# A change to a kernel

A Trainium2 kernel in raw Bass. Each change is traced through the code before it is run; then its result is given, and at the end why.

## The inputs

From the reference program:

~~~python
kernel_name = 'mk_macaron_d2_jaxref_r4_c1d1af'
~~~

The reference program's inputs, by name, type and shape:

~~~text
L0_attn_x: float32 [8, 1024, 256]
L0_attn_Wqkv_w: float32 [768, 256]
L0_attn_Wqkv_b: float32 [768]
L0_attn_out_w: float32 [256, 256]
L0_attn_out_b: float32 [256]
L0_attn_gamma_raw: float32 [16]
L0_ffn_w_gate: float32 [704, 256]
L0_ffn_w_up: float32 [704, 256]
L0_ffn_w_down: float32 [256, 704]
L1_attn_w_q: float32 [256, 256]
L1_attn_w_k: float32 [256, 256]
L1_attn_w_v: float32 [256, 256]
L1_attn_w_o: float32 [256, 256]
L1_attn_gate: float32 [16]
L1_attn_memories: float32 [4, 16, 16, 16]
L1_attn_memory_norms: float32 [4, 16, 16]
L1_ffn_W1: float32 [1024, 256]
L1_ffn_b1: float32 [1024]
L1_ffn_W2: float32 [256, 1024]
L1_ffn_b2: float32 [256]
~~~

## The kernel

This version passes the check below. Parts that the changes do not touch are left out, as marked.

~~~python
from contextlib import ExitStack
import concourse.bass as bass
from concourse import mybir
P = 128
D = 256
NT = 64
NS = 16
NF = 704
NG = 2 * NF
FF = 1024
EPS_LN = 1e-5
EPS_A = 1e-6
# ... lines 13 to 20 left out
def macaron(nc, x, wgu, wd, wqkv, bqkv, bv, wo0, bo0, gam, w1, b1, w2, b2, aw, awo, gate, mem, mnorm, cst, out):
    pwd = nc.dram_tensor("pw_scratch", [16, 256], F32, kind="Internal").ap()
    top = ExitStack()
    with top:
        def sb(stack, name, shape, dt=F32):
            return stack.enter_context(nc.sbuf_tensor(name, shape, dt))
        def sem(name):
            return top.enter_context(nc.semaphore("s_" + name))
        PSA = top.enter_context(nc.psum_tensor("ps", [P, 4096], F32))
        PS = [PSA[:, 512 * i:512 * i + 512] for i in range(8)]
        s3 = lambda a: a.rearrange("p (b i) -> p b i", i=16)
        cast16 = lambda a, n: a.rearrange("p (b o) -> p b o", o=1).broadcast_to([P, n, 16])
        def packed(v, a0, n):
            f = v[:, 2 * a0:2 * (a0 + n), :]
            return bass.AP(tensor=f.tensor, offset=f.offset, ap=[list(f.ap[0]), [64, n], [48, 2], [1, 16]])
# ... lines 36 to 42 left out
        bd = sb(top, "bd", [P, P])
        par = sb(top, "par", [P, 2])
# ... lines 45 to 68 left out
        sc = [sb(f0, f"fsc{i}", [P, 44]) for i in range(3)]
# ... lines 70 to 75 left out
        a0 = ExitStack()
        a0WH = sb(a0, "a0wh", [P, 2, 768], R32)
        a0WL = sb(a0, "a0wl", [P, 2, 768], R32)
        a0WO = sb(a0, "a0wo", [P, 2, D])
        bq = sb(a0, "a0bq", [P, 4])
        bm = sb(a0, "a0bm", [P, 4])
        bvt = sb(a0, "a0bv", [P, D])
        bot = sb(a0, "a0bo", [P, D])
# ... lines 84 to 99 stand in the diff
        lay1 = top.enter_context(ExitStack())
        W1T = sb(lay1, "W1T", [P, 2, FF], R32)
        W2T = sb(lay1, "W2T", [P, 8, D], R32)
        B1 = sb(lay1, "B1", [P, 8])
        B2 = sb(lay1, "B2", [P, D])
# ... lines 105 to 148 left out
        s_xd = sem("xd")
# ... lines 150 to 166 left out
        def spread(pool, S, i):
            F = 16 * S + i
            b = F % 2
            pool.wait_ge(s_ag, F + 1)
            pool.tensor_scalar(ve[b][:, :], mv[b][:, :, 1], EPS_LN, None, ALU.add).then_inc(s_ve, 1)
            pool.wait_ge(s_ve, F + 1)
            pool.tensor_tensor(rs[b][:, :], ve[b][:, :], nhalf[:, :], ALU.pow).then_inc(s_rs, 1)
            pool.wait_ge(s_rs, F + 1)
            pool.tensor_tensor(nb[b][:, :], mv[b][:, :, 0], rs[b][:, :], ALU.mult).then_inc(s_nb, 1)
            pool.wait_ge(s_nb, 2 * F + 1)
            pool.tensor_scalar(nb[b][:, :], nb[b][:, :], -1.0, None, ALU.mult).then_inc(s_nb, 1)
        def norm(act, S, i):
# ... lines 179 to 185 left out
            for j in range(4):
                t = act.activation(XN[:, j, :], X[:, 4 * i + j, :], ACT.Identity,
                                   scale=rs[b][:, j:j + 1], bias=nb[b][:, j:j + 1])
            t.then_inc(s_xn, 1)
        def add_bias(pool, S, i, bias, count):
            pool.wait_ge(s_xn, 16 * S + i + 1)
            for j in range(4):
                t = pool.tensor_tensor(X[:, 4 * i + j, :], X[:, 4 * i + j, :], bias, ALU.add)
            t.then_inc(s_xb, 1)
# ... lines 195 to 224 left out
        am = PS[5][:, 256:300]
# ... lines 226 to 318 left out
        def start_dve(dve):
            def scale(n):
# ... lines 321 to 547 left out
        def ffn0_dve(dve, S):
            tb = 32 * S
            for n in range(NT + 5):
# ... lines 551 to 576 left out
                if n < NT:
# ... lines 578 to 585 left out
                    dve.tensor_reduce(am, s3(H[u][:, :]), AX, ALU.max, apply_absolute_value=True).then_inc(s_ham, 1)
# ... lines 587 to 619 left out
        def ffn0_end(e, S):
            e.wait_ge(s_dn, 32 * S + NT)
            e.wait_ge(s_he, 32 * S + NT)
            e.wait_ge(s_hx, 32 * S + NT)
            e.wait_ge(s_xd, 64 * S + NT)
# ... lines 625 to 649 stand in the diff
                                2: [("p", i, 2), ("p", i, 3)], 3: []}[n % 4]
        ring0 = numbered(slots0())
        order0 = list(ring0)
        bank0 = lambda *name: PS[ring0[name] % 6]
        def emptied0(kind, n, q=0):
            if kind == "t":
# ... lines 656 to 667 stand in the diff
            sp.dma_start(bvt[:, :], bv.broadcast_to([P, D])).then_inc(d_a0, 16)
            sp.dma_start(bot[:, :], bo0.broadcast_to([P, D])).then_inc(d_a0, 16)
            sp.dma_start(g1[:, 0:1], gam).then_inc(d_a0, 16)
# ... lines 671 to 705 stand in the diff
            dve.reciprocal(g1[:, 3:4], g1[:, 2:3]).then_inc(s_gb, 1)
            dve.wait_ge(s_gb, 2)
# ... lines 708 to 710 left out
            for j in range(7):
                n = 2 ** j
                dve.wait_ge(s_gb, 5 + j)
                dve.tensor_scalar(pw[:, 128 + n:128 + 2 * n], pw[:, 128:128 + n], pw[:, 127 + n:128 + n], None,
# ... lines 715 to 736 stand in the diff
                if at >= 6:
                    pe.wait_ge(*emptied0(*order0[at - 6]))
                return PS[at % 6]
            def turn_x(i):
                for k in range(2):
                    bank = take("t", i, k)
# ... lines 743 to 745 left out
            def proj(i, os):
                F = 16 + i
                for o in os:
                    bank = take("p", i, o)
                    pe.wait_ge(s_xl, 2 * F + 2)
                    sl = slice(128 * o, 128 * o + 128)
                    for k in range(2):
# ... lines 753 to 778 stand in the diff
            for n in range(NT + 2):
                m = n - 1
                i, j = n // 4, n % 4
                if n < NT:
                    F = 16 + i
                    ts = slice(128 * j, 128 * j + 128)
                    bank = take("v", n)
                    for k in range(2):
                        t = mm3(pe, bank[:, 0:256], XTH[F % 2][:, k, ts], XTL[F % 2][:, k, ts],
                                a0WH[:, k, 512:768], a0WL[:, k, 512:768], k == 0, k == 1)
                    t.then_inc(s_vp, 1)
                    bank = take("k", n)
                    if j == 0:
                        pe.wait_ge(s_pa, 4 * i + 4)
                        pe.wait_ge(s_qp, 2 * i + 2)
                    for k in range(2):
# ... lines 795 to 814 stand in the diff
                    for k in range(2):
# ... lines 816 to 834 stand in the diff
                    if j == 1:
                        proj(i + 1, (0, 1))
                    if j == 2:
                        proj(i + 1, (2, 3))
        def attn0_act(act):
            def turn_x(i):
                if i > 1:
                    act.wait_ge(s_vp, 4 * (i - 2) + 4)
                for k in range(2):
                    turn_act(act, 16 + i, k, bank0("t", i, k))
# ... lines 845 to 862 stand in the diff
            proj(0, (2, 3))
            norm(act, 1, 1)
# ... lines 865 to 872 stand in the diff
                if n < NT and j == 3 and i + 2 < NS:
                    norm(act, 1, i + 2)
# ... lines 875 to 881 left out
        def attn0_dve(dve):
            def low(i):
                for k in range(2):
                    low_dve(dve, 16 + i, k, bank0("t", i, k))
# ... lines 886 to 955 stand in the diff
                if n < NT and i + 1 < NS:
                    if j == 0:
                        low(i + 1)
# ... lines 959 to 968 stand in the diff
            e.wait_ge(s_xd, 64 + NT)
            e.wait_ge(s_xb, NS)
        d_b1, d_w = sem("d_b1"), [sem("d_w1"), sem("d_w2")]
        s_tern, s_ternp = sem("tern"), sem("ternp")
        s_u1, s_ge, s_hh, s_hl, s_d1 = sem("u1"), sem("ge"), sem("hh"), sem("hl"), sem("d1")
        d_out = sem("d_out")
        LAG = 5
        def ffn1_set_sp(sp):
            ffn0_end(sp, 2)
            sp.dma_start(B1[:, :], b1).then_inc(d_b1, 16)
            sp.dma_start(B2[:, :], b2.broadcast_to([P, D])).then_inc(d_b1, 16)
# ... lines 980 to 983 left out
        def ffn1_set_dve(dve):
            ffn0_end(dve, 2)
            for n, dst in enumerate((W1T, W2T)):
# ... lines 987 to 991 left out
                dve.tensor_reduce(a1_[:, 0:1], tam[n][:, :], AX, ALU.add).then_inc(s_tern, 1)
# ... lines 993 to 1001 left out
                dve.scalar_tensor_tensor(out=dst[:, :, :].rearrange("p k n -> p (k n)"), in0=ws[:, :],
                                         scalar=a1_[:, 2:3], in1=a[:, :], op0=ALU.is_gt,
                                         op1=ALU.subtract).then_inc(s_tern, 1)
# ... lines 1005 to 1013 left out
        def ffn1_pe(pe, S):
# ... lines 1015 to 1023 left out
            for m in range(8 * NS + LAG):
# ... lines 1025 to 1039 left out
                if m >= LAG:
# ... lines 1041 to 1046 left out
                    for j in range(4):
                        o = PS[4 + 2 * v + j // 2][:, 256 * (j % 2):256 * (j % 2) + 256]
                        js = slice(128 * j, 128 * j + 128)
                        pe.matmul(o, Hh[w][:, js], W2T[:, f, :], start=(f == 0 and j % 2 == 0), stop=False,
                                  skip_group_check=True)
                        t = pe.matmul(o, Hl[w][:, js], W2T[:, f, :], start=False, stop=(f == 7),
                                      skip_group_check=True)
# ... lines 1054 to 1078 left out
        def ffn1_dve(dve, S):
# ... lines 1080 to 1088 left out
            for m in range(8 * NS + LAG):
                i, f = m // 8, m % 8
                if m < 8 * NS:
                    dve.wait_ge(s_hh, tb + m + 1)
                    dve.tensor_tensor(Hl[m % 8][:, :], Hf[m % 4][:, :], Hh[m % 8][:, :].bitcast(F32),
                                      ALU.subtract).then_inc(s_hl, 1)
# ... lines 1095 to 1100 left out
                if q >= 0 and q % 8 == 7:
# ... lines 1102 to 1105 left out
                    for j in range(4):
                        o = PS[4 + 2 * v + j // 2][:, 256 * (j % 2):256 * (j % 2) + 256]
                        n = 4 * i + j
                        dve.scalar_tensor_tensor(out=X[:, n, :], in0=o, scalar=0.5, in1=X[:, n, :], op0=ALU.mult,
                                                 op1=ALU.add).then_inc(s_xd, 1)
# ... lines 1111 to 1114 left out
        def ffn1_end(e):
            e.wait_ge(s_d1, 8 * NS)
            e.wait_ge(s_hh, 8 * NS)
            e.wait_ge(s_xd, 64 * 3 + NT)
            e.wait_ge(s_xb, 2 * NS)
        def store_sp(sp):
            for i in range(NS):
                sp.wait_ge(s_xd, 64 * 5 + 4 * i + 4)
# ... lines 1123 to 1125 left out
        d_aw, d_a1 = sem("d_aw"), sem("d_a1")
        s_a1h, s_a1l, s_mb, s_g1a, s_g1, s_hs, s_v1z = (sem("a1h"), sem("a1l"), sem("mb"), sem("g1a"), sem("g1"),
                                                      sem("hs"), sem("v1z"))
        n_pj, n_ex, n_el, n_skm, n_scan, n_pd = sem("n_pj"), sem("n_ex"), sem("n_el"), sem("n_skm"), sem("n_scan"), sem("n_pd")
        n_vp, n_v, n_kx, n_kp, n_rl, n_rle = sem("n_vp"), sem("n_v"), sem("n_kx"), sem("n_kp"), sem("n_rl"), sem("n_rle")
        n_sc, n_am, n_it, n_av, n_up, n_ss = sem("n_sc"), sem("n_am"), sem("n_it"), sem("n_av"), sem("n_up"), sem("n_ss")
# ... lines 1132 to 1137 stand in the diff
                m, i = n - 9, n // 4 + 1
                if n < NT:
                    yield from [("v", n), ("k", n), ("r", n), ("s", n, 0), ("s", n, 1)]
                if 0 <= m < NT:
                    yield ("m", m, 0)
# ... lines 1143 to 1161 left out
        def emptied1(kind, n, q=0):
# ... lines 1163 to 1169 left out
        def attn1_set_sp(sp):
# ... lines 1171 to 1173 left out
            sp.dma_start(gt[:, 0, :], gate.broadcast_to([P, 16])).then_inc(d_a1, 16)
# ... lines 1175 to 1221 left out
        def attn1_pe(pe):
            def take(*name):
                at = ring1[name]
                if at >= 6:
                    pe.wait_ge(*emptied1(*order1[at - 6]))
                return PS[at % 6]
# ... lines 1228 to 1243 left out
            def first(n):
                i, j = n // 4, n % 4
                F = 64 + i
                ts = slice(128 * j, 128 * j + 128)
# ... lines 1248 to 1261 left out
                for k in range(2):
                    pe.matmul(bank[:, 32 * k:32 * k + 32], SQ[i % 4][:, k, ts], NB[:, k, :], start=True, stop=True,
                              skip_group_check=True)
                for k in range(2):
                    t = pe.matmul(bank[:, 64:80], KC[:, k, ts], hsel[:, k, :], start=(k == 0), stop=(k == 1),
                                  skip_group_check=True)
                t.then_inc(n_rl, 1)
            def scores(n, g):
                i, ts = n // 4, slice(128 * (n % 4), 128 * (n % 4) + 128)
                banks = {q: take("s", n, q) for q in g}
                for r in range(4):
                    for q in g:
                        gs = slice(32 * q, 32 * q + 32)
                        t = pe.matmul(banks[q][:, 128 * r:128 * r + 128], SM[i % 2][gs, r % 2, r // 2, ts],
                                      SQ[i % 4][gs, r // 2, ts], start=True, stop=True)
                        if r == 3:
                            t.then_inc(n_sc, 1)
            def enter(n):
                tq = slice(128 * (n % 4), 128 * (n % 4) + 128)
                pe.wait_ge(n_v, n + 1)
# ... lines 1282 to 1288 stand in the diff
                    t.then_inc(n_it, 1)
            def values(n, g):
                pe.wait_ge(n_am, 4 * n + g[1] + 1)
                for r in range(4):
                    for q in g:
                        h = 8 * (r // 2) + 2 * q + r % 2
                        t = pe.matmul(PS[6][32 * q:32 * q + 32, 128 * (r // 2):128 * (r // 2) + 128],
                                      a1V[n % 2][:, h, :], a1A[:, 4 * q + r, :], start=(n % 8 == 0 and r == 0),
                                      stop=True, skip_group_check=True)
                t.then_inc(n_av, 1)
            def grow(n):
# ... lines 1300 to 1306 stand in the diff
                                      start=True, stop=True)
                    t.then_inc(n_up, 1)
            def recall(m, k):
                tq = slice(128 * (m % 4), 128 * (m % 4) + 128)
                bank = take("m", m, k)
# ... lines 1312 to 1373 left out
        def attn1_act(act):
# ... lines 1375 to 1379 left out
            def proj(i, os):
                w = i % 2
                for o in os:
# ... lines 1383 to 1389 left out
                    act.activation(dst, bank[:, :], ACT.Relu, scale=-1.0).then_inc(n_ex, 1)
                    act.wait_ge(n_ex, 8 * i + 2 * o + 1)
                    act.activation(dst, dst, ACT.Exp, scale=-1.0).then_inc(n_ex, 1)
                if 2 in os:
                    for o in (2, 3):
                        act.wait_ge(n_el, 4 * i + o + 1)
                        for m in range(2):
                            t = act.activation(SM[w][:, m, o - 2, :], SK[w][:, o - 2, :], ACT.Copy,
                                               scale=par[:, m:m + 1])
# ... lines 1399 to 1404 left out
            for n in range(NT + 13):
                m, i = n - 9, n // 4 + 1
                if n < NT:
# ... lines 1408 to 1414 stand in the diff
                    act.wait_ge(n_kx, n + 1)
                    act.activation(a1KP[n % 2][:, :], bank1("k", n)[:, 0:256], ACT.Copy).then_inc(n_kp, 1)
# ... lines 1417 to 1419 left out
                    act.activation(REL[(n // 8) % 2][:, n % 8, :], bank1("r", n)[:, 0:80],
                                   ACT.Copy).then_inc(n_rle, 1)
                if 0 <= n - 1 < NT:
# ... lines 1423 to 1426 left out
                    act.activation(NU[p % 2][:, :], PS[6][:, 0:256], ACT.Copy).then_inc(n_nu, 1)
                if n < NT and n % 4 == 3 and i + 1 < NS:
                    norm(act, 4, i + 1)
                if 0 <= m - 1 < NT:
# ... lines 1431 to 1434 left out
                    act.activation(a1YT[p % 2][:, :], bank1("y", p)[:, 0:256], ACT.Copy).then_inc(n_yte, 1)
# ... lines 1436 to 1446 left out
        def attn1_dve(dve):
# ... lines 1448 to 1491 left out
            def resid(p):
# ... lines 1493 to 1495 left out
                dve.tensor_tensor(X[:, p, :], bank1("o", p)[:, 0:256], X[:, p, :], ALU.add).then_inc(s_xd, 1)
# ... lines 1497 to 1505 left out
            for n in range(NT + 13):
# ... lines 1507 to 1521 left out
                if 0 <= m < NT:
                    recalled(m, 0)
# ... lines 1524 to 1538 stand in the diff
                    mask(n, (2, 3))
                if n < NT and n % 4 == 2 and i + 1 < NS:
# ... lines 1541 to 1567 left out
                if n < NT and n % 8 == 7:
# ... lines 1569 to 1576 left out
                    dve.tensor_tensor(v4(R[:, :]), v4(R[:, :]), bcm(sx[0][:, :]), ALU.subtract).then_inc(n_wz, 1)
# ... lines 1578 to 1592 left out
        def attn1_pool(pool):
# ... lines 1594 to 1601 left out
            for n in range(NT + 13):
# ... lines 1603 to 1607 left out
                if 0 <= m < NT:
# ... lines 1609 to 1612 left out
                    pool.tensor_tensor(lower, lower, PR[:, :, 2:4, :].rearrange("p k m f -> p k (m f)"),
                                       ALU.add).then_inc(n_p, 1)
# ... lines 1615 to 1617 left out
                    pool.tensor_tensor(y2, PR[:, :, 0, :], PR[:, :, 1, :], ALU.add).then_inc(n_p, 1)
                    pool.wait_ge(n_p, 3 * m + 2)
                    pool.wait_ge(n_loc, m + 1)
                    pool.tensor_tensor(Y[u][:, :], Y[u][:, :], LOC[:, m % 8, :], ALU.add).then_inc(n_p, 1)
        def attn1_end(e):
            e.wait_ge(n_op, NT)
            e.wait_ge(n_yte, NT)
            e.wait_ge(s_xd, 64 * 4 + NT)
        block = top.enter_context(nc.Block())
        @block.sync
# ... lines 1628 to 1633 stand in the diff
        @block.scalar
        def _(act):
# ... lines 1636 to 1638 left out
            attn0_ready(act)
# ... lines 1640 to 1702 left out
def kernel(L0_attn_x, L0_attn_Wqkv_w, L0_attn_Wqkv_b, L0_attn_out_w, L0_attn_out_b, L0_attn_gamma_raw,
           L0_ffn_w_gate, L0_ffn_w_up, L0_ffn_w_down, L1_attn_w_q, L1_attn_w_k, L1_attn_w_v, L1_attn_w_o,
           L1_attn_gate, L1_attn_memories, L1_attn_memory_norms, L1_ffn_W1, L1_ffn_b1, L1_ffn_W2, L1_ffn_b2):
    import numpy as np
    import concourse.bacc as bacc
    from concourse.bass_utils import run_bass_kernel_spmd as run
    a = np.asarray
    c = np.ascontiguousarray
# ... lines 1711 to 1719 stand in the diff
    cst[4, :, 1] = (np.arange(128) // 16) % 2 == 1
    ins = {
# ... lines 1722 to 1730 stand in the diff
        "w1": c(a(L1_ffn_W1).T),
        "b1": c(a(L1_ffn_b1).reshape(8, 128).T),
        "w2": c(a(L1_ffn_W2).T),
        "b2": c(a(L1_ffn_b2).reshape(1, 256)),
        "aw": c(np.concatenate([a(L1_attn_w_q).T, a(L1_attn_w_k).T, a(L1_attn_w_v).T], axis=1)),
        "awo": c(a(L1_attn_w_o).T),
# ... lines 1737 to 1748 left out
~~~

## The check

Each version is built for the chip and then run in the instruction-level simulator with its race detector on. The run must end, and the outputs must be finite and agree with the reference within bounds. A version can fail by a data race, a semaphore race, a deadlock, NaN or inf, wrong values, a read of memory that it has not written, or a refusal by the build. The simulator fills memory that was never written with NaN and refuses most reads of bytes that still belong to an earlier tile.

## Change 1, to the kernel above

~~~diff
--- before.py
+++ after.py
@@ -84,16 +84,22 @@
         pw = sb(a0, "a0pw", [16, 256])
         rev = sb(a0, "a0rev", [P, P])
         g1 = sb(a0, "a0g1", [16, 4])
-        DT = sb(a0, "a0DT", [P, 16, P])
-        GQ = sb(a0, "a0GQ", [P, 2, P])
-        QM = [sb(a0, f"a0qm{i}", [P, 2, 2, 512]) for i in range(2)]
+        DT = sb(a0, "a0DT", [P, 2, 4, 64])
+        KD = sb(a0, "a0KD", [P, 16])
+        GQ = sb(a0, "a0GQ", [P, 2, 64])
+        par25 = sb(a0, "a0par", [P, 2])
+        QT = [sb(a0, f"a0qt{i}", [P, 2, 512]) for i in range(2)]
+        KM = [sb(a0, f"a0km{i}", [P, 2, 1024]) for i in range(2)]
         KT = [sb(a0, f"a0kt{i}", [P, 2, 512]) for i in range(2)]
         QP = [sb(a0, f"a0qp{i}", [P, 2, 512]) for i in range(2)]
-        a0A = sb(a0, "a0A", [P, 16, P])
-        a0V = [sb(a0, f"a0v{i}", [P, 16, 32]) for i in range(3)]
+        a0A = [sb(a0, f"a0A{i}", [P, 1024]) for i in range(2)]
+        Vr = [sb(a0, f"a0vr{i}", [P, D]) for i in range(2)]
+        Vt = [sb(a0, f"a0vt{i}", [P, D]) for i in range(3)]
+        VP = [sb(a0, f"a0vp{i}", [P, 2, D]) for i in range(2)]
+        Kr = [sb(a0, f"a0kr{i}", [P, D]) for i in range(2)]
         a0KP = [sb(a0, f"a0kp{i}", [P, D]) for i in range(2)]
-        a0tmp = sb(a0, "a0tmp", [P, D])
-        a0S = [sb(a0, f"a0S{i}", [P, 2, P]) for i in range(2)]
+        a0tmp = [sb(a0, f"a0tmp{i}", [P, D]) for i in range(2)]
+        a0S = [sb(a0, f"a0S{i}", [P, 2, P]) for i in range(4)]
         a0YT = [sb(a0, f"a0YT{i}", [P, D]) for i in range(2)]
         a0.close()
         lay0.close()
@@ -625,25 +631,25 @@
         d_wqkv, d_a0, d_pw, d_hank = sem("d_wqkv"), sem("d_a0"), sem("d_pw"), sem("d_hank")
         s_a0h, s_a0l, s_bm, s_ga, s_gb, s_dt, s_dte = (sem("a0h"), sem("a0l"), sem("bm"), sem("ga"), sem("gb"),
                                                       sem("dt"), sem("dte"))
-        s_pz = sem("pz")
-        s_pj, s_pa, s_qp, s_vp, s_ve0 = sem("pj"), sem("pa"), sem("qp"), sem("vp"), sem("ve0")
-        s_kx, s_kp, s_sc, s_am, s_it = sem("kx"), sem("kp"), sem("sc"), sem("am"), sem("it")
+        s_pz, d_vp = sem("pz"), sem("d_vp")
+        s_pj, s_pa, s_qp, s_vp, s_vr, s_vt = sem("pj"), sem("pa"), sem("qp"), sem("vp"), sem("vr"), sem("vt")
+        s_kx, s_kr, s_kp, s_sc, s_am, s_it = sem("kx"), sem("kr"), sem("kp"), sem("sc"), sem("am"), sem("it")
         s_av, s_up, s_ss, s_ye, s_op = sem("av"), sem("up"), sem("ss"), sem("ye"), sem("op")
-        entered = lambda n: 7 * (n // 8) + n % 8
-        grown = lambda n: 7 * (n // 8) + min(n % 8 + 1, 7)
-        masked = lambda n: 13 * (n // 8) + (1, 2, 4, 6, 8, 10, 12, 13)[n % 8]
-        stated = lambda n: 13 * (n // 8) + (1, 3, 5, 7, 9, 11, 13, 13)[n % 8]
+        entered = lambda j: 15 * (j // 16) + j % 16
+        grown = lambda j: 15 * (j // 16) + min(j % 16 + 1, 15)
+        masked = lambda j: 29 * (j // 16) + max(2 * (j % 16), 1)
+        stated = lambda j: 29 * (j // 16) + min(2 * (j % 16) + 1, 29)
         def numbered(names):
             return {name: i for i, name in enumerate(names)}
         def slots0():
             yield from [("t", 0, 0), ("t", 0, 1), *[("p", 0, o) for o in range(4)]]
             for n in range(NT + 2):
                 if n < NT:
-                    yield from [("v", n), ("k", n), ("s", n, 0), ("s", n, 1)]
+                    yield from [("v", n), ("k", n), *[("s", n, q) for q in range(4)]]
+                    if n % 8 < 7:
+                        yield ("u", n)
                 if n >= 2:
                     yield ("o", n - 2)
-                if n < NT:
-                    yield from [("s", n, 2), ("s", n, 3)]
                 i = n // 4 + 1
                 if n < NT and i < NS:
                     yield from {0: [("t", i, 0), ("t", i, 1)], 1: [("p", i, 0), ("p", i, 1)],
@@ -656,12 +662,14 @@
                 return s_xl, 32 + 2 * n + q + 1
             if kind == "p":
                 return (s_qp, 2 * n + q + 1) if q < 2 else (s_pa, 4 * n + q + 1)
-            return {"v": (s_ve0, n + 1), "k": (s_kp, n + 1), "s": (s_am, 4 * n + q + 1),
-                    "o": (s_xd, 64 + n + 1)}[kind]
+            return {"v": (s_vr, n + 1), "k": (s_kr, n + 1), "s": (s_am, 4 * n + q + 1),
+                    "u": (s_ss, masked(2 * n + 1)), "o": (s_xd, 64 + n + 1)}[kind]
+        hankel = QP[0][:, :, :].rearrange("p k t -> p (k t)")
         def attn0_set_sp(sp):
             ffn0_end(sp, 0)
-            WS = QM[0][:, :, :, :].rearrange("p m k t -> p (m k t)")[:, 0:1536].rearrange("p (k n) -> p k n", k=2)
-            sp.dma_start(WS, wqkv.rearrange("(k p) n -> p k n", p=P)).then_inc(d_wqkv, 16)
+            for k in range(2):
+                sp.dma_start(KM[k][:, :, :].rearrange("p k t -> p (k t)")[:, 0:768],
+                             wqkv[128 * k:128 * k + 128, :]).then_inc(d_wqkv, 16)
             sp.dma_start(rev[:, :], cst[1]).then_inc(d_a0, 16)
             sp.dma_start(a0WO[:, :, :], wo0.rearrange("(k p) n -> p k n", p=P)).then_inc(d_a0, 16)
             sp.dma_start(bq[:, :], bqkv).then_inc(d_a0, 16)
@@ -671,35 +679,39 @@
             sp.wait_ge(s_gb, 12)
             sp.dma_start(pwd[:, :], pw[:, :]).then_inc(d_pw, 16)
             sp.wait_ge(d_pw, 16)
-            hank = bass.AP(tensor=pwd.tensor, offset=0, ap=[[1, P], [256, 16], [1, P]])
-            sp.dma_start(a0A[:, :, :], hank).then_inc(d_hank, 16)
+            for m in range(2):
+                rows = slice(64 * m, 64 * m + 64)
+                hank = bass.AP(tensor=pwd.tensor, offset=256 * m + 64, ap=[[1, 64], [512, 8], [1, 64]])
+                sp.dma_start(hankel[rows, 0:512].rearrange("p (a t) -> p a t", a=8), hank).then_inc(d_hank, 16)
+                last = bass.AP(tensor=pwd.tensor, offset=127, ap=[[1, 64], [256, 16], [1, 4]])
+                sp.dma_start(hankel[rows, 512:576].rearrange("p (a t) -> p a t", a=16), last).then_inc(d_hank, 16)
             for k in range(2):
-                rep = bass.AP(tensor=pwd.tensor, offset=8 * k * 256 + 128, ap=[[256, 8], [0, 16], [1, P]])
+                rep = bass.AP(tensor=pwd.tensor, offset=8 * k * 256 + 128, ap=[[256, 8], [0, 16], [1, 64]])
                 sp.dma_start(GQ[:, k, :], rep).then_inc(d_hank, 16)
         def attn0_set_act(act):
             ffn0_end(act, 0)
-            WS = QM[0][:, :, :, :].rearrange("p m k t -> p (m k t)")[:, 0:1536].rearrange("p (k n) -> p k n", k=2)
-            act.wait_ge(d_wqkv, 16)
+            act.wait_ge(d_wqkv, 32)
             for k in range(2):
-                act.activation(a0WH[:, k, :], WS[:, k, :], ACT.Copy).then_inc(s_a0h, 1)
+                act.activation(a0WH[:, k, :], KM[k][:, :, :].rearrange("p k t -> p (k t)")[:, 0:768],
+                               ACT.Copy).then_inc(s_a0h, 1)
             act.wait_ge(d_a0, 96)
             act.activation(g1[:, 1:2], g1[:, 0:1], ACT.Exp, scale=-1.0).then_inc(s_ga, 1)
-            for q in range(4):
-                act.wait_ge(s_dt, q + 1)
-                act.activation(DT[:, 4 * q:4 * q + 4, :].rearrange("p h t -> p (h t)"), PS[q][:, :],
-                               ACT.Copy).then_inc(s_dte, 1)
+            act.wait_ge(s_dt, 2)
+            act.activation(DT[:, :, :, :].rearrange("p k q t -> p (k q t)"), PS[0][:, :], ACT.Copy)
+            act.activation(KD[:, :], PS[1][:, 0:64].rearrange("p (h t) -> p h t", h=16)[:, :, 0], ACT.Copy).then_inc(s_dte, 1)
         def attn0_set_dve(dve):
             ffn0_end(dve, 0)
-            WS = QM[0][:, :, :, :].rearrange("p m k t -> p (m k t)")[:, 0:1536].rearrange("p (k n) -> p k n", k=2)
             for k in range(2):
                 dve.wait_ge(s_a0h, k + 1)
-                dve.tensor_tensor(a0WL[:, k, :], WS[:, k, :], a0WH[:, k, :].bitcast(F32),
-                                  ALU.subtract).then_inc(s_a0l, 1)
+                dve.tensor_tensor(a0WL[:, k, :], KM[k][:, :, :].rearrange("p k t -> p (k t)")[:, 0:768],
+                                  a0WH[:, k, :].bitcast(F32), ALU.subtract).then_inc(s_a0l, 1)
             dve.wait_ge(d_a0, 96)
             dve.wait_ge(d_par, 16)
-            dve.tensor_tensor(bm[:, 0:2], bq[:, 0:2], par[:, 0:1].broadcast_to([P, 2]), ALU.mult)
-            dve.tensor_tensor(bm[:, 2:4], bq[:, 0:2], par[:, 1:2].broadcast_to([P, 2]), ALU.mult)
             dve.tensor_scalar(bq[:, 2:4], bq[:, 2:4], 0.25, None, ALU.mult).then_inc(s_bm, 1)
+            dve.wait_ge(s_bm, 1)
+            dve.tensor_tensor(bm[:, 0:2], bq[:, 2:4], par[:, 0:1].broadcast_to([P, 2]), ALU.mult)
+            dve.tensor_tensor(bm[:, 2:4], bq[:, 2:4], par[:, 1:2].broadcast_to([P, 2]), ALU.mult)
+            dve.tensor_scalar(par25[:, :], par[:, :], 0.25, None, ALU.mult).then_inc(s_bm, 1)
             dve.wait_ge(s_ga, 1)
             dve.tensor_scalar(g1[:, 2:3], g1[:, 1:2], 1.0, None, ALU.add).then_inc(s_gb, 1)
             dve.wait_ge(s_gb, 1)
@@ -715,22 +727,32 @@
                                   ALU.mult).then_inc(s_gb, 1)
         def attn0_set_pe(pe):
             ffn0_end(pe, 0)
-            pe.wait_ge(d_hank, 48)
+            pe.wait_ge(d_hank, 96)
             pe.wait_ge(d_a0, 96)
-            for q in range(4):
-                pe.matmul(PS[q][:, :], rev[:, :], a0A[:, 4 * q:4 * q + 4, :].rearrange("p h t -> p (h t)"),
-                          start=True, stop=True).then_inc(s_dt, 1)
+            pe.matmul(PS[0][:, :], rev[:, :], hankel[:, 0:512], start=True, stop=True).then_inc(s_dt, 1)
+            pe.matmul(PS[1][:, 0:64], rev[:, :], hankel[:, 512:576], start=True, stop=True).then_inc(s_dt, 1)
         def attn0_set_pool(pool):
             ffn0_end(pool, 0)
-            for v in a0V:
-                t = pool.memset(v[:, :, :], 0.0)
+            for v in VP:
+                pool.memset(v[64:128, :, 0:128], 0.0)
+                t = pool.memset(v[0:64, :, 128:256], 0.0)
             t.then_inc(s_pz, 1)
         def attn0_ready(e):
             e.wait_ge(s_a0l, 2)
-            e.wait_ge(s_bm, 1)
-            e.wait_ge(d_hank, 48)
-            e.wait_ge(s_dte, 4)
+            e.wait_ge(s_bm, 2)
+            e.wait_ge(d_hank, 96)
+            e.wait_ge(s_dte, 1)
             e.wait_ge(s_pz, 1)
+        def attn0_sp(sp):
+            attn0_ready(sp)
+            for n in range(NT):
+                sp.wait_ge(s_vt, n + 1)
+                if n > 1:
+                    sp.wait_ge(s_av, n - 1)
+                for m in range(2):
+                    for h in range(2):
+                        sp.dma_start(VP[n % 2][64 * m:64 * m + 64, h, 128 * m:128 * m + 128],
+                                     Vt[n % 3][64 * h:64 * h + 64, 128 * m:128 * m + 128]).then_inc(d_vp, 16)
         def attn0_pe(pe):
             def take(*name):
                 at = ring0[name]
@@ -753,26 +775,61 @@
                         t = mm3(pe, bank[:, :], a0WH[:, k, sl], a0WL[:, k, sl], XTH[F % 2][:, k, :],
                                 XTL[F % 2][:, k, :], k == 0, k == 1)
                     t.then_inc(s_pj, 1)
-            def scores(n, g):
-                qb, ts = (n // 4) % 2, slice(128 * (n % 4), 128 * (n % 4) + 128)
-                banks = {q: take("s", n, q) for q in g}
-                for r in range(4):
-                    for q in g:
-                        gs = slice(32 * q, 32 * q + 32)
-                        t = pe.matmul(banks[q][:, 128 * r:128 * r + 128], KT[qb][gs, r // 2, ts],
-                                      QM[qb][gs, r % 2, r // 2, ts], start=True, stop=True)
-                        if r == 3:
-                            t.then_inc(s_sc, 1)
-            def values(m, g):
-                c, w = m % 8, m % 3
-                pe.wait_ge(s_am, 4 * m + g[1] + 1)
-                for r in range(4):
-                    for q in g:
-                        h = 8 * (r // 2) + 2 * q + r % 2
-                        t = pe.matmul(PS[6][32 * q:32 * q + 32, 128 * (r // 2):128 * (r // 2) + 128],
-                                      a0V[w][:, h, :], a0A[:, 4 * q + r, :], start=(c == 0 and r == 0), stop=True,
-                                      skip_group_check=True)
+            def scores(n):
+                w = (n // 4) % 2
+                banks = [take("s", n, q) for q in range(4)]
+                for h in range(2):
+                    ts = slice(128 * (n % 4) + 64 * h, 128 * (n % 4) + 64 * h + 64)
+                    ks = slice(256 * (n % 4) + 128 * h, 256 * (n % 4) + 128 * h + 128)
+                    for k in range(2):
+                        for q in range(4):
+                            gs = slice(32 * q, 32 * q + 32)
+                            c = 128 * k + 64 * h
+                            t = pe.matmul(banks[q][:, c:c + 64], KM[w][gs, k, ks], QT[w][gs, k, ts],
+                                          start=True, stop=True)
+                            if h == 1 and k == 1:
+                                t.then_inc(s_sc, 1)
+            def enter(m):
+                if m:
+                    pe.wait_ge(s_ye, m)
+                for h in range(2):
+                    j = 2 * m + h
+                    if j % 16:
+                        pe.wait_ge(s_ss, stated(j - 1))
+                        ts = slice(128 * (m % 4) + 64 * h, 128 * (m % 4) + 64 * h + 64)
+                        for k in range(2):
+                            c = 128 * k + 64 * h
+                            t = pe.matmul(PS[6][:, c:c + 64], a0S[(j - 1) % 4][:, k, :], QP[(m // 4) % 2][:, k, ts],
+                                          start=(k == 0 and (h == 0 or m % 8 == 0)), stop=False,
+                                          skip_group_check=True)
+                        t.then_inc(s_it, 1)
+            def values(m):
+                pe.wait_ge(d_vp, 64 * m + 64)
+                pe.wait_ge(s_am, 4 * m + 4)
+                for h in range(2):
+                    for k in range(2):
+                        for q in range(4):
+                            c = 128 * k + 64 * h
+                            t = pe.matmul(PS[6][32 * q:32 * q + 32, c:c + 64],
+                                          VP[m % 2][:, h, 4 * k + q:256:8],
+                                          a0A[m % 2][:, 256 * q + c:256 * q + c + 64], start=False, stop=True,
+                                          skip_group_check=True)
                 t.then_inc(s_av, 1)
+            def grow(n):
+                pe.wait_ge(s_kp, n + 1)
+                pe.wait_ge(s_vt, n + 1)
+                if n:
+                    pe.wait_ge(s_ss, masked(2 * n - 2))
+                banks = [PS[7], take("u", n) if n % 8 < 7 else None]
+                for k in range(2):
+                    for h in range(2 if n % 8 < 7 else 1):
+                        rows = slice(64 * h, 64 * h + 64)
+                        v = Vt[n % 3][rows, 4 * k:4 * k + 4]
+                        v = bass.AP(tensor=v.tensor, offset=v.offset, ap=[list(v.ap[0]), [1, 4], [128, 2], [8, 16]])
+                        t = pe.matmul(banks[h][:, 128 * k:128 * k + 128],
+                                      a0KP[n % 2][rows, 128 * k:128 * k + 128], v, start=True, stop=True)
+                        if k == 1:
+                            t.then_inc(s_up, 1)
             turn_x(0)
             proj(0, (0, 1))
             proj(0, (2, 3))
@@ -795,20 +852,13 @@
                         t = pe.transpose(bank[:, 128 * k:128 * k + 128], KT[i % 2][:, k, ts], ident[:, :])
                     t.then_inc(s_kx, 1)
                 if 0 <= m < NT:
-                    pe.wait_ge(s_ve0, m + 1)
-                    if m:
-                        pe.wait_ge(s_ye, m)
-                    if m % 8:
-                        pe.wait_ge(s_ss, stated(m - 1))
-                        tm = slice(128 * (m % 4), 128 * (m % 4) + 128)
-                        for k in range(2):
-                            t = pe.matmul(PS[6][:, 128 * k:128 * k + 128], a0S[(m + 1) % 2][:, k, :],
-                                          QP[(m // 4) % 2][:, k, tm], start=(k == 0), stop=False,
-                                          skip_group_check=True)
-                        t.then_inc(s_it, 1)
-                    values(m, (0, 1))
+                    enter(m)
                 if n < NT:
-                    scores(n, (0, 1))
+                    scores(n)
+                if 0 <= m < NT:
+                    values(m)
+                if n < NT:
+                    grow(n)
                 if n >= 2:
                     bank = take("o", n - 2)
                     pe.wait_ge(s_ye, n - 1)
@@ -816,19 +866,6 @@
                         t = pe.matmul(bank[:, 0:256], a0YT[n % 2][:, 128 * k:128 * k + 128], a0WO[:, k, :],
                                       start=(k == 0), stop=(k == 1))
                     t.then_inc(s_op, 1)
-                if 0 <= m < NT:
-                    if m % 8 < 7:
-                        pe.wait_ge(s_kp, m + 1)
-                        if m:
-                            pe.wait_ge(s_ss, masked(m - 1))
-                        for k in range(2):
-                            ks = slice(128 * k, 128 * k + 128)
-                            t = pe.matmul(PS[7][:, ks], a0KP[m % 2][:, ks], packed(a0V[m % 3], 4 * k, 4),
-                                          start=True, stop=True)
-                        t.then_inc(s_up, 1)
-                    values(m, (2, 3))
-                if n < NT:
-                    scores(n, (2, 3))
                 if n < NT and i + 1 < NS:
                     if j == 0:
                         turn_x(i + 1)
@@ -845,18 +882,21 @@
             def proj(i, os):
                 w = i % 2
                 if i > 1 and os[0] == 0:
-                    act.wait_ge(s_it, entered(4 * (i - 2) + 3))
+                    act.wait_ge(s_sc, 16 * (i - 2) + 16)
+                    act.wait_ge(s_it, entered(8 * (i - 2) + 7))
                 for o in os:
                     bank = bank0("p", i, o)
                     act.wait_ge(s_pj, 4 * i + o + 1)
                     if o < 2:
+                        act.activation(QT[w][:, o, :], bank[:, :], ACT.Identity,
+                                       bias=bq[:, o:o + 1]).then_inc(s_pa, 1)
+                    else:
+                        act.activation(KT[w][:, o - 2, :], bank[:, :], ACT.Identity, scale=0.25, bias=bq[:, o:o + 1])
                         for m in range(2):
-                            t = act.activation(QM[w][:, m, o, :], bank[:, :], ACT.Identity, scale=par[:, m:m + 1],
-                                               bias=bm[:, 2 * m + o:2 * m + o + 1])
+                            t = act.activation(KM[w][:, o - 2, :].rearrange("p (b m t) -> p b m t", b=8, m=2)[:, :, m, :],
+                                               bank[:, :].rearrange("p (b t) -> p b t", b=8), ACT.Identity,
+                                               scale=par25[:, m:m + 1], bias=bm[:, 2 * m + o - 2:2 * m + o - 1])
                         t.then_inc(s_pa, 1)
-                    else:
-                        act.activation(KT[w][:, o - 2, :], bank[:, :], ACT.Identity, scale=0.25,
-                                       bias=bq[:, o:o + 1]).then_inc(s_pa, 1)
             norm(act, 1, 0)
             turn_x(0)
             proj(0, (0, 1))
@@ -865,8 +905,17 @@
             for n in range(NT + 1):
                 m = n - 1
                 i, j = n // 4, n % 4
+                if n < NT:
+                    act.wait_ge(s_vp, n + 1)
+                    if n > 1:
+                        act.wait_ge(s_vt, n - 1)
+                    act.activation(Vr[n % 2][:, :], bank0("v", n)[:, 0:256], ACT.Copy).then_inc(s_vr, 1)
+                    act.wait_ge(s_kx, n + 1)
+                    if n > 1:
+                        act.wait_ge(s_kp, n - 1)
+                    act.activation(Kr[n % 2][:, :], bank0("k", n)[:, 0:256], ACT.Copy).then_inc(s_kr, 1)
                 if m >= 0:
-                    act.wait_ge(s_av, 2 * m + 2)
+                    act.wait_ge(s_av, m + 1)
                     if m > 1:
                         act.wait_ge(s_op, m - 1)
                     act.activation(a0YT[m % 2][:, :], PS[6][:, 0:256], ACT.Copy).then_inc(s_ye, 1)
@@ -886,70 +935,61 @@
             def late(i):
                 for o in range(2):
                     dve.wait_ge(s_pa, 4 * i + o + 1)
+                    if i > 1:
+                        dve.wait_ge(s_it, entered(8 * (i - 2) + 7))
                     dve.scalar_tensor_tensor(
-                        out=QP[i % 2][:, o, :].rearrange("p (j t) -> p j t", j=4),
-                        in0=bank0("p", i, o)[:, :].rearrange("p (j t) -> p j t", j=4), scalar=bq[:, o:o + 1],
-                        in1=GQ[:, o:o + 1, :].broadcast_to([P, 4, P]), op0=ALU.add, op1=ALU.mult).then_inc(s_qp, 1)
-            def decay(n, g):
-                for q in g:
+                        out=QP[i % 2][:, o, :].rearrange("p (j t) -> p j t", j=8),
+                        in0=bank0("p", i, o)[:, :].rearrange("p (j t) -> p j t", j=8), scalar=bq[:, o:o + 1],
+                        in1=GQ[:, o:o + 1, :].broadcast_to([P, 8, 64]), op0=ALU.add, op1=ALU.mult).then_inc(s_qp, 1)
+            def decay(n):
+                for q in range(4):
                     dve.wait_ge(s_sc, 4 * n + q + 1)
-                    if n:
-                        dve.wait_ge(s_av, 2 * (n - 1) + g[0] // 2 + 1)
+                    if n > 1 and q == 0:
+                        dve.wait_ge(s_av, n - 1)
+                    tab = DT[:, :, q, :]
+                    tab = bass.AP(tensor=tab.tensor, offset=tab.offset,
+                                  ap=[list(tab.ap[0]), list(tab.ap[1]), [0, 2], [1, 64]])
                     dve.tensor_tensor(
-                        a0A[:, 4 * q:4 * q + 4, :].rearrange("p (k m) t -> p k (m t)", k=2),
-                        bank0("s", n, q)[:, :].rearrange("p (k f) -> p k f", k=2),
-                        DT[:, :, :].rearrange("p (k g m) t -> p g k (m t)", k=2, m=2)[:, q, :, :],
+                        a0A[n % 2][:, 256 * q:256 * q + 256].rearrange("p (k h t) -> p k h t", k=2, h=2),
+                        bank0("s", n, q)[:, 0:256].rearrange("p (k h t) -> p k h t", k=2, h=2), tab,
                         ALU.mult).then_inc(s_am, 1)
+            def state(j):
+                u = j % 4
+                dve.wait_ge(s_up, grown(j))
+                if j > 2 and j % 16 != 2:
+                    dve.wait_ge(s_it, entered(j - 3))
+                bank = PS[7] if j % 2 == 0 else bank0("u", j // 2)
+                dve.tensor_tensor(
+                    a0S[u][:, :, :] if j % 16 == 0 else a0tmp[j % 2][:, :].rearrange("p (k v) -> p k v", k=2),
+                    bank[:, 0:256].rearrange("p (k v) -> p k v", k=2),
+                    bd[:, :].rearrange("p (o v) -> p o v", o=1).broadcast_to([P, 2, P]),
+                    ALU.mult).then_inc(s_ss, 1)
+                if j % 16:
+                    dve.wait_ge(s_ss, masked(j))
+                    for k in range(2):
+                        t = dve.scalar_tensor_tensor(
+                            out=a0S[u][:, k, :], in0=a0S[(j - 1) % 4][:, k, :], scalar=GQ[:, k, 63:64],
+                            in1=a0tmp[j % 2][:, 128 * k:128 * k + 128], op0=ALU.mult, op1=ALU.add)
+                    t.then_inc(s_ss, 1)
             for k in range(8):
                 stats(dve, 1, 0, k)
             low(0)
             late(0)
             for k in range(8):
                 stats(dve, 1, 1, k)
-            for n in range(NT + 2):
-                m = n - 1
+            for n in range(NT + 3):
                 i, j = n // 4, n % 4
-                if n < NT:
-                    dve.wait_ge(s_vp, n + 1)
-                    if n > 2:
-                        dve.wait_ge(s_av, 2 * (n - 3) + 2)
-                    dve.tensor_tensor(
-                        packed(a0V[n % 3], 0, 8),
-                        bank0("v", n)[:, 0:256].rearrange("p (a m e) -> p a m e", m=2, e=16),
-                        bvt[:, :].rearrange("p (a m e) -> p a m e", m=2, e=16), ALU.add).then_inc(s_ve0, 1)
-                    dve.wait_ge(s_kx, n + 1)
-                    if n > 1:
-                        dve.wait_ge(s_up, grown(n - 2))
-                    dve.tensor_tensor(
-                        a0KP[n % 2][:, :].rearrange("p (h j) -> p h j", j=16),
-                        bank0("k", n)[:, 0:256].rearrange("p (h j) -> p h j", j=16),
-                        DT[:, :, 127:128].broadcast_to([P, 16, 16]), ALU.mult).then_inc(s_kp, 1)
-                    decay(n, (0, 1))
-                if 0 <= m < NT and m % 8 < 7:
-                    u = m % 2
-                    dve.wait_ge(s_up, grown(m))
-                    if m:
-                        dve.wait_ge(s_it, entered(m - 1))
-                    dve.tensor_tensor(
-                        a0S[u][:, :, :] if m % 8 == 0 else a0tmp[:, :].rearrange("p (k v) -> p k v", k=2),
-                        PS[7][:, 0:256].rearrange("p (k v) -> p k v", k=2),
-                        bd[:, :].rearrange("p (o v) -> p o v", o=1).broadcast_to([P, 2, P]),
-                        ALU.mult).then_inc(s_ss, 1)
-                    if m % 8:
-                        dve.wait_ge(s_ss, masked(m))
-                        for k in range(2):
-                            t = dve.scalar_tensor_tensor(
-                                out=a0S[u][:, k, :], in0=a0S[1 - u][:, k, :], scalar=GQ[:, k, 127:128],
-                                in1=a0tmp[:, 128 * k:128 * k + 128], op0=ALU.mult, op1=ALU.add)
-                        t.then_inc(s_ss, 1)
-                if n < NT:
-                    decay(n, (2, 3))
-                if n >= 2:
-                    p = n - 2
+                if n >= 3:
+                    p = n - 3
                     dve.wait_ge(s_op, p + 1)
                     if p % 4 == 0:
                         dve.wait_ge(s_xb, p // 4 + 1)
                     dve.tensor_tensor(X[:, p, :], bank0("o", p)[:, 0:256], X[:, p, :], ALU.add).then_inc(s_xd, 1)
+                if n < NT:
+                    decay(n)
+                    state(2 * n)
+                    if n % 8 < 7:
+                        state(2 * n + 1)
                 if n < NT and j == 2 and i + 2 < NS:
                     for k in range(8):
                         stats(dve, 1, i + 2, k)
@@ -959,10 +999,29 @@
                     if j == 1:
                         late(i + 1)
         def attn0_pool(pool):
-            pool.wait_ge(d_a0, 96)
-            for i in range(NS):
-                spread(pool, 1, i)
-                add_bias(pool, 1, i, bot[:, :], 0)
+            attn0_ready(pool)
+            spread(pool, 1, 0)
+            add_bias(pool, 1, 0, bot[:, :], 0)
+            spread(pool, 1, 1)
+            add_bias(pool, 1, 1, bot[:, :], 0)
+            for n in range(NT):
+                i, j = n // 4, n % 4
+                pool.wait_ge(s_vr, n + 1)
+                if n > 2:
+                    pool.wait_ge(d_vp, 64 * (n - 3) + 64)
+                    pool.wait_ge(s_up, grown(2 * (n - 3) + 1))
+                pool.tensor_tensor(Vt[n % 3][:, :], Vr[n % 2][:, :], bvt[:, :], ALU.add).then_inc(s_vt, 1)
+                pool.wait_ge(s_kr, n + 1)
+                if n > 1:
+                    pool.wait_ge(s_up, grown(2 * (n - 2) + 1))
+                pool.tensor_tensor(a0KP[n % 2][:, :].rearrange("p (h j) -> p h j", j=16),
+                                   Kr[n % 2][:, :].rearrange("p (h j) -> p h j", j=16),
+                                   KD[:, :].rearrange("p (h o) -> p h o", o=1).broadcast_to([P, 16, 16]),
+                                   ALU.mult).then_inc(s_kp, 1)
+                if j == 2 and i + 2 < NS:
+                    spread(pool, 1, i + 2)
+                if j == 3 and i + 2 < NS:
+                    add_bias(pool, 1, i + 2, bot[:, :], 0)
         def attn0_end(e):
             e.wait_ge(s_op, NT)
             e.wait_ge(s_ye, NT)
@@ -1132,6 +1191,10 @@
         n_nu, n_nx, n_dn, n_loc = sem("n_nu"), sem("n_nx"), sem("n_dn"), sem("n_loc")
         n_rsum, n_wz, n_wx, n_cf = sem("n_rsum"), sem("n_wz"), sem("n_wx"), sem("n_cf")
         n_mo, n_pr, n_p, n_yx, n_yte, n_op = sem("n_mo"), sem("n_pr"), sem("n_p"), sem("n_yx"), sem("n_yte"), sem("n_op")
+        entered1 = lambda n: 7 * (n // 8) + n % 8
+        grown1 = lambda n: 7 * (n // 8) + min(n % 8 + 1, 7)
+        masked1 = lambda n: 13 * (n // 8) + (1, 2, 4, 6, 8, 10, 12, 13)[n % 8]
+        stated1 = lambda n: 13 * (n // 8) + (1, 3, 5, 7, 9, 11, 13, 13)[n % 8]
         def slots1():
             yield from [("t", 0, 0), ("t", 0, 1), *[("p", 0, o) for o in range(4)]]
             for n in range(NT + 13):
@@ -1282,7 +1345,7 @@
                 if n:
                     pe.wait_ge(n_nu, n)
                 if n % 8:
-                    pe.wait_ge(n_ss, stated(n - 1))
+                    pe.wait_ge(n_ss, stated1(n - 1))
                     for k in range(2):
                         t = pe.matmul(PS[6][:, 128 * k:128 * k + 128], a1S[(n + 1) % 2][:, k, :],
                                       SQ[(n // 4) % 4][:, k, tq], start=(k == 0), stop=False, skip_group_check=True)
@@ -1300,7 +1363,7 @@
                 if n % 8 < 7:
                     pe.wait_ge(n_kp, n + 1)
                     if n:
-                        pe.wait_ge(n_ss, masked(n - 1))
+                        pe.wait_ge(n_ss, masked1(n - 1))
                     for k in range(2):
                         ks = slice(128 * k, 128 * k + 128)
                         t = pe.matmul(PS[7][:, ks], a1KP[n % 2][:, ks], packed(a1V[n % 2], 4 * k, 4),
@@ -1408,7 +1471,7 @@
                     act.wait_ge(n_vp, n + 1)
                     if n > 1:
                         act.wait_ge(n_av, 2 * (n - 2) + 2)
-                        act.wait_ge(n_up, grown(n - 2))
+                        act.wait_ge(n_up, grown1(n - 2))
                     act.activation(packed(a1V[n % 2], 0, 8),
                                    bank1("v", n)[:, 0:256].rearrange("p (a m e) -> p a m e", m=2, e=16),
                                    ACT.Copy).then_inc(n_v, 1)
@@ -1524,15 +1587,15 @@
                 if 0 <= n - 1 < NT and (n - 1) % 8 < 7:
                     p = n - 1
                     u = p % 2
-                    dve.wait_ge(n_up, grown(p))
+                    dve.wait_ge(n_up, grown1(p))
                     if p:
-                        dve.wait_ge(n_it, entered(p - 1))
+                        dve.wait_ge(n_it, entered1(p - 1))
                     dst = a1S[u] if p % 8 == 0 else a1tmp
                     dve.tensor_tensor(dst[:, :, :], PS[7][:, 0:256].rearrange("p (k v) -> p k v", k=2),
                                       bd[:, :].rearrange("p (o v) -> p o v", o=1).broadcast_to([P, 2, P]),
                                       ALU.mult).then_inc(n_ss, 1)
                     if p % 8:
-                        dve.wait_ge(n_ss, masked(p))
+                        dve.wait_ge(n_ss, masked1(p))
                         dve.tensor_tensor(a1S[u][:, :, :], a1S[1 - u][:, :, :], a1tmp[:, :, :],
                                           ALU.add).then_inc(n_ss, 1)
                 if n < NT:
@@ -1628,6 +1691,7 @@
         def _(sp):
             set_sp(sp)
             attn0_set_sp(sp)
+            attn0_sp(sp)
             ffn1_set_sp(sp)
             attn1_set_sp(sp)
             store_sp(sp)
@@ -1711,9 +1775,12 @@
     wg, wu = a(L0_ffn_w_gate), a(L0_ffn_w_up)
     wgu = np.concatenate([wg, wu], axis=0)
     bqkv = a(L0_attn_Wqkv_b)
+    eo = np.arange(256).reshape(8, 2, 16).transpose(1, 2, 0).reshape(256)
+    wqkv = a(L0_attn_Wqkv_w).T
+    wqkv = np.concatenate([wqkv[:, 0:512], wqkv[:, 512:768][:, eo]], axis=1)
     cst = np.zeros((5, 128, 128), np.float32)
     cst[0] = np.eye(128)
-    cst[1] = np.eye(128)[::-1]
+    cst[1] = np.kron(np.eye(2), np.eye(64)[::-1])
     cst[2] = np.triu(np.ones((128, 128)))
     cst[3] = np.kron(np.eye(8), np.ones((16, 16)))
     cst[4, :, 0] = (np.arange(128) // 16) % 2 == 0
@@ -1722,9 +1789,9 @@
         "x": c(a(L0_attn_x).reshape(8192, 256)),
         "wgu": c(wgu),
         "wd": c(a(L0_ffn_w_down)),
-        "wqkv": c(a(L0_attn_Wqkv_w).T),
+        "wqkv": c(wqkv),
         "bqkv": c(bqkv[0:512].reshape(4, 128).T),
-        "bv": c(bqkv[512:768].reshape(1, 256)),
+        "bv": c(bqkv[512:768][eo].reshape(1, 256)),
         "wo0": c(a(L0_attn_out_w).T),
         "bo0": c(a(L0_attn_out_b).reshape(1, 256)),
         "gam": c(a(L0_attn_gamma_raw).reshape(16, 1)),
~~~

### Trace

1. Diff inventory.
- Buffers: DT, GQ and QM shrink or go. KD, par25, QT, KM, Vr, Vt, VP and Kr arrive; a0A and a0tmp become pairs, a0S four.
- Semaphores: d_vp, s_vr, s_vt and s_kr are new, s_ve0 goes. The lambdas entered, grown, masked and stated now count half blocks j; ring0 gains ("u", n).
- Setup: weights staged in KM, Hankel table in hankel (QP[0]), d_hank 96, s_dte 1, s_bm 2.
- attn0_sp is new: four SBUF-to-SBUF DMAs per n, from Vt into VP.
- PE: scores, enter, values, grow. ACT: proj, Vr, Kr. DVE: decay, state, residual at n-3. Pool: Vt, a0KP.
- attn1: lambdas renamed with a 1. Host: eo reorders V, and the reversal matrix is block 64.

2. Setup tables. `hank` gives row p, head 2a+m, the value pw[64+p+t]. Block reversal makes it pw[127+t-r]. From the doubling lines, pw[127+n] is the n-th power. KD's `last` gives pw[127+63-r], power 63-r. GQ starts at 128, so its column 63 is power 64. The largest index is 193, below 256. DMAs on d_hank: two per m plus two, so 6*16 = 96, matching the wait. PS[0] columns a*64+t match DT's (k q t).

3. Head order. eo is (m, e, a), flat m*128+8e+a. `VP[m % 2][:, h, 4 * k + q:256:8]` takes 32 columns ordered m, e; output row 32q+16m+e is head 8k+2q+m. grow's pattern [1,4],[128,2],[8,16] is 128 elements in the same order. KM blocks: ks = 256j+128h agrees with "(b m t)" for b = 2j+h. par25 and pre-scaled bq carry the same 0.25. Values agree.

4. Do the counters hold? s_ss: j=0 gives 1, j=1 gives 2 then 3, j=14 gives 28 and 29, j=16 gives 30. masked(1)=2, masked(14)=28, stated(14)=29, masked(16)=30. s_up makes 15 per eight n; grown(15)=15, grown(16)=16. s_it: entered(15)=15, entered(16)=15, entered(17)=16. All agree.

5. `if j > 2 and j % 16 != 2` skips a wait. At j=18, a0S[2] still held S(14), read by enter at j=15. Is that write unordered? state(18) runs in DVE trip 9 after decay(9), which waits s_av 8, so values(7) is complete, and enter(7) precedes it on PE. The Trainium skill says matmuls complete in program order. Closed.

6. PS[6] accumulation. For m%8 nonzero, the start at h=0, k=0 clears the bank's bits on all four quadrants; later enter writes overwrite clear bits, and values add. For m=0 or 8, only h=1 enters and starts at column 64; values h=0 then meets clear bits and overwrites. Trainium skill page "PSUM — Partial Sum Buffer" states this clear-versus-add rule. `pe.wait_ge(s_ye, m)` protects the ACT read.

7. Banks. v0 at ring position 6 waits on t00, and u0 at 12 waits on v0. s11 waits on u0 through s_ss 2, delivered in DVE trip 0. In trip n+1, o(n-2) is emptied by DVE before decay(n+1), so s banks waiting on it get freed. grow puts row halves in PS[7] and the u bank, so different row tiles never share a bank. At n%8=7 no u is taken. No cycle appears.

8. WAR on ordinary buffers. Vr waits s_vt n-1, Kr s_kp n-1, a0A s_av n-1, a0KP s_up of n-2; QT and KM wait s_sc 16(i-2)+16, QP waits s_it of half block 8(i-2)+7. The removed DVE wait on s_vp mattered to XTL reuse; ACT turn_x still waits s_vp 4(i-2)+4 ahead of low, though low_dve's body is left out. DVE's last trip 65 handles residual 62, and trip 66 handles 63, within NT+3.

9. Space: growth is 9800 bytes per partition in a0; the kernel's whole total cannot be formed from the printed lines. Memsets begin at partitions 0 and 64, and Pool touches only SBUF.

10. d_vp next. SP for block n waits `s_vt, n + 1` and, for n > 1, `s_av, n - 1`, then issues four DMAs, each adding 16. PE waits `d_vp, 64 * m + 64`. First trips: DMAs of n=0 and n=1 need only s_vt 1 and 2, no s_av. Is n=1's issue held until n=0's land? SP never waits on d_vp. PE in trip 1 issues the v(1) matmuls before values(0), so ACT can write Vr[1] and Pool Vt[1] while the first four DMAs are still moving. Pool waits on d_vp only for n > 2. Thus eight DMAs can be in flight when PE waits d_vp >= 64.

11. Middle trip, m=10: PE waits 704. DMA group 11 needs s_av 10, which is values(9), and that needs d_vp 640. Group 10 need not have landed. Increments of groups 10 and 11 can both count toward 704. Last trip: m=63 waits 4096, the total, and is sound. Pool's wait 64*(n-3)+64 at n=3 is 64, and it orders the Vt[0] overwrite. At that point groups 1 and 2 may have issued; group 2 implies values(0), but group 1 need not follow group 0's landing. The same ambiguity applies.

12. Does issuing from one SP queue rescue it? Trainium skill page "DMA: Bandwidth & Descriptors" says completion is not FIFO per issuing engine, and that two DMAs in flight sharing a semaphore can let a wait pass before the earlier one has landed. The wait at 64 is met by different sets of increments. Setup semaphores such as d_hank are waited for only at their total, so they lack this. No other printed chain closes it: s_vt, s_av and s_up do not report arrival of the current group.

13. Weighing: arithmetic, PSUM flags, ring and counters trace clean. The intermediate waits on d_vp are the open fault, present structurally from n=0 and n=1 on. The data hazard on VP and Vt follows from the same ambiguity, but the semaphore ambiguity is met first. The forecast is a semaphore race on d_vp; the remaining doubt is whether the detector treats one queue's completions as ordered.

Verdict before the run: it fails with a semaphore race (chance of passing: 24 in 100).

### Result

The version failed with a semaphore race.

~~~text
SemaphoreRace: SP (I-109) increments semaphore 184:s_d_vp from 64 to 80 and is not ordered after PE (I-22049)'s wait for it >= 64, which can be met by SP (I-104) (incremented it to 16), SP (I-105) (incremented it to 32), SP (I-106) (incremented it to 48), SP (I-107) (incremented it to 64) and also by SP (I-105) (incremented it to 32), SP (I-106) (incremented it to 48), SP (I-107) (incremented it to 64) and this update: on hardware the wait may pass after either.
~~~

## Trying a fix

Steps 10 to 12 found this fault. PE (I-22049) waits for s_d_vp >= 64, its wait for group 0. SP (I-104) to (I-107) raise it from 0 to 64; SP (I-109) is a later copy free to count. SP must order each group after the previous group's landing; `attn0_sp` can do so without another semaphore.

~~~diff
--- before.py
+++ after.py
@@ -748,4 +748,6 @@
             for n in range(NT):
                 sp.wait_ge(s_vt, n + 1)
+                if n:
+                    sp.wait_ge(d_vp, 64 * n)
                 if n > 1:
                     sp.wait_ge(s_av, n - 1)
~~~

Before group n, SP waits for 64*n, the exact total of groups 0 to n-1. Every later increment then follows all those counted by PE's 64*m+64 and by Pool's 64*(n-3)+64. No cycle is added, since the preceding group has already been issued and its landing needs no engine. No semaphore or SBUF bytes are added. What remains is a second fault hidden in left-out lines, such as the order of reuse of XTL or a bank. Chance of passing: 84 in 100.

The patched version passed the check.

The run confirms that the wait on `d_vp` was the fault and that nothing behind it fails the check; the patched version was not run on a chip. The patch cures the fault but orders more than needed: groups n-1 and n fill different `VP` buffers, and their copies no longer overlap. "SP must order each group" is too strong: a semaphore per `VP` buffer in `attn0_sp`, `values` and `attn0_pool` is another place to mend.

## Why change 1 failed

By the Trainium skill's DMA page, completion is not FIFO per issuing engine, and copies in flight on one semaphore can fill each other's count. A wait is sound when each uncounted increment is ordered after the wait, or after the increments that it counts. Before the change no DMA stood here: DVE wrote `a0V` itself, and its in-order `s_ve0` released PE.

A chip would be exposed as well: PE could multiply by `VP` rows not yet landed, and the page reports stale data from this pattern on trn2. This kernel's damage on a chip is not run.

The trace in hindsight. The trace's forecast was right. Steps 10 and 11 decided it: SP "never waits on d_vp", and the wait at 64 has more than one way to be met. Step 12 tied that to completion order. Its remaining doubt is settled for this wait: here the checker does not take the increments of one queue's copies as ordered. One detail of step 8 is false: it calls trip 65 the last DVE trip, but `range(NT + 3)` ends at trip 66, which handles residual 63; this does not touch the verdict. The recount of space gives 2450 more fp32 values, 9800 bytes, and the total for `d_hank` is 96. Steps 8 and 9 leaned on left-out lines, the body of `low_dve` and the space total; the patched version settles both only as far as the check goes.

To carry over. When a change adds a DMA stream whose consumer waits at intermediate counts, check whether the next group can be issued before the counted one has landed; if so, a single shared semaphore does not show which group has landed, even from one queue.
